# A change to a kernel

A Trainium2 kernel in raw Bass. Each change is traced through the code before it is run; then its result is given, and at the end why.

## The inputs

From the reference program:

~~~python
kernel_name = 'mk_gnn_preln_d4_gnn_r32_b2fad2'
~~~

The reference program's inputs, by name, type and shape:

~~~text
x: float32 [3125, 128]
src: int32 [50000]
dst: int32 [50000]
edge_attr_16: float32 [50000, 16]
edge_type_500: int32 [50000]
L0_gnn_lin_w: float32 [3, 128, 128]
L0_gnn_edge_w1: float32 [3, 16, 128]
L0_gnn_edge_b1: float32 [3, 128]
L0_gnn_edge_w2: float32 [3, 128, 128]
L0_gnn_edge_b2: float32 [3, 128]
L0_gnn_bias: float32 [3, 128]
L0_gnn_ln_w: float32 [3, 128]
L0_gnn_ln_b: float32 [3, 128]
L1_gnn_W_neigh: float32 [128, 128]
L1_gnn_b_neigh: float32 [128]
L1_gnn_W_edge: float32 [128, 256]
L1_gnn_b_edge: float32 [128]
L1_gnn_W_lin: float32 [128, 256]
L1_gnn_b_lin: float32 [128]
L2_gnn_w_m1: float32 [256, 128]
L2_gnn_b_m1: float32 [128]
L2_gnn_w_m2: float32 [128, 128]
L2_gnn_b_m2: float32 [128]
L2_gnn_w_u1: float32 [256, 128]
L2_gnn_b_u1: float32 [128]
L2_gnn_w_u2: float32 [128, 128]
L2_gnn_b_u2: float32 [128]
L2_gnn_gamma: float32 [128]
L2_gnn_beta: float32 [128]
L3_gnn_rel_emb: float32 [500, 128]
L3_gnn_W_neighbor: float32 [128, 128]
L3_gnn_loop_weight: float32 [128, 128]
~~~

## The kernel

This version passes the check below. Parts that the changes do not touch are left out, as marked.

~~~python
from contextlib import ExitStack
import numpy as np
import concourse.bass as bass
from concourse import mybir
F32 = mybir.dt.float32
I32 = mybir.dt.int32
BF16 = mybir.dt.bfloat16
ALU = mybir.AluOpType
ACT = mybir.ActivationFunctionType
AX = mybir.AxisListType
D = 128
N = 3125
E = 50000
DE = 16
NRELS = 500
LAYERS = 3
EPS = 1e-5
NB = -(-N // 128)
NP = NB * 128
CB = 5
CH = NB // CB
CW = CB * 128
U = 8
H = U // 2
ITERS = -(-E // (128 * U))
TILES = ITERS * U
HALVES = 2 * ITERS
WIN = 128
TB = 4
TR = NRELS // TB
MS = 2 * D + 1
NACC = 4
DUMP = NP
WEIGHTS = ["lin0", "lin1", "lin2", "ew0", "ew1", "ew2", "neigh", "edge_a", "edge_b", "l1_a", "l1_b",
           "m1_a", "m1_b", "m2", "u1_a", "u1_b", "u2", "neighbor", "loop"]
ROWS = ["lnw0", "lnw1", "lnw2", "lnb0", "lnb1", "lnb2", "bias0", "bias1", "bias2", "eb0", "eb1", "eb2",
        "b_neigh", "b_edge", "b_lin", "b_m1", "b_m2", "b_u1", "b_u2", "gamma", "beta"]
class Count:
    def __init__(self, by=1, start=1):
        self.by, self.start, self.n, self.var = by, start, 0, None
    def enter(self, var, per, first=0):
        self.var, self.per, self.first, self.n0 = var, per, first, self.n
    def leave(self, trips):
        assert self.n - self.n0 == self.per, (self.n, self.n0, self.per)
        self.n, self.var = self.n0 + self.per * trips, None
    def next(self, back=0):
        self.n += 1
        return self.now(back)
    def now(self, back=0):
        k = self.start + self.by * (self.n - back)
        if self.var is None:
            return k
        per = self.by * self.per
        return self.var * per + (k - self.first * per)
def build(nc, x_in, src_in, dst_in, typ_in, srcrow_in, dstrow_in, dstgrp_in, ea_in, w_in, w1_in, rows_in, cols_in, rel_in, relblk_in, out):
    ctx = ExitStack()
    with ctx:
        def sb(name, shape, dt=F32):
            return ctx.enter_context(nc.sbuf_tensor(name, shape, dt))
        def sem(name):
            return ctx.enter_context(nc.semaphore(name))
        def dram(name, shape, dt=F32):
            return nc.dram_tensor(name, shape, dt, kind="Internal").ap()
# ... lines 64 to 70 left out
        acc = sb("acc", [128, 2, NP])
# ... lines 72 to 103 left out
        before = sb("before", [128, 2, H])
# ... lines 105 to 109 left out
        base_row, unfit = sb("base_row", [1, HALVES], I32), sb("unfit", [1, 1])
        general = sb("general", [1, 1], I32)
# ... lines 112 to 129 left out
        ps = ctx.enter_context(nc.psum_tensor("ps", [128, 4096], F32))
# ... lines 131 to 141 left out
        ea_h = [sem(f"ea_h{k}") for k in range(2)]
        drow_in = [sem(f"drow_in{k}") for k in range(2)]
        win_in = [sem(f"win_in{k}") for k in range(2)]
        flag_made = sem("flag_made")
        passed = sem("passed")
        stored = sem("stored")
        consts = sem("consts")
        dve_c = sem("dve_c")
        act_c = sem("act_c")
        pool_c = sem("pool_c")
        hot = sem("hot")
        deg_mm = sem("deg_mm")
        seg = sem("seg")
        ps_full = sem("ps_full")
        zmm = sem("zmm")
        relu = sem("relu")
        msg_s = sem("msg_s")
        full = sem("full")
        pe_n = sem("pe_n")
        act_n = sem("act_n")
        dve_n = sem("dve_n")
        eq_s, diff_s, abs_s, mrg, summed, where = (sem(n) for n in ("eq_s", "diff_s", "abs_s", "mrg", "summed", "where"))
        W = {n: wts[:, k, :] for k, n in enumerate(WEIGHTS)}
        def row(name, blocks=CB):
            k = ROWS.index(name)
            return rows[:, k:k + 1, :].to_broadcast([128, blocks, D])
        def row1(name):
            return rows[:, ROWS.index(name), :]
        def blk(c):
            return bass.ds(c * CB, CB)
        def nodes(c):
            return bass.ds(c * CW, CW)
# ... lines 174 to 177 left out
        BANKS = [(k, min(512, NP - k)) for k in range(0, NP, 512)]
        def ln_dve(t):
            return [t + "." + k for k in ("st", "mv", "ve", "r0", "r1", "r2", "r3", "r4", "co")]
        def ln_act(t):
            return [t + ".sd", t + ".out"]
        def gcn(last):
            return {
                "pe": ["ta", "mb", "tr"] + (["mm", "mz"] if last else ["mm"]),
                "act": ["sa", "sb"] + ln_act("n") + (ln_act("m") + ["hT"] if last else ["hT", "tab"]),
                "dve": ["c0", "c1", "c2", "c3", "c4"] + ln_dve("n") + ["w", "b"]
                + (["xn", "xw"] + ln_dve("m") + ["hn", "kp", "zs"] if last else ["hd"]),
            }
        STEPS = {
# ... lines 191 to 205 left out
        PHASES = list(STEPS)
        STEP0 = 32
        done_in = {e: [] for e in ("pe", "act", "dve")}
        def at(e, ph, c, name, back=0):
            names = STEPS[ph][e]
            before = sum(CH * len(STEPS[p][e]) for p in PHASES[:PHASES.index(ph)])
            return c * len(names) + (STEP0 + before + names.index(name) + 1 - back * len(names))
        def end(e, ph):
            return at(e, ph, CH - 1, STEPS[ph][e][-1])
        step_sem = {"pe": pe_n, "act": act_n, "dve": dve_n}
        def tick(e, ph, name, ins):
            assert name == STEPS[ph][e][len(done_in[e]) % len(STEPS[ph][e])], (e, ph, name)
            done_in[e].append(name)
            ins.then_inc(step_sem[e], 1)
        def phase_over(e, ph):
            assert done_in[e] == STEPS[ph][e], (e, ph)
            done_in[e].clear()
        STORES = {"start": 1, "gcn0": 1, "gcn1": 1, "gcn2": 1, "sage": 2, "mlp": 1, "rel": 1}
        def stored_at(ph, c, k=0, back=0):
            before = sum(CH * STORES[p] for p in PHASES[:PHASES.index(ph)])
            return c * STORES[ph] + (1 + before + k + 1 - back * STORES[ph])
        def all_stored(ph):
            return stored_at(ph, CH - 1, STORES[ph] - 1)
        GRP_CHAIN = 10
        DEG_CHAIN = 23
        DEG_READY = DEG_CHAIN
        PASSES = ["gcn0", "gcn1", "gcn2", "sage", "mlp", "rel"]
        GCN = PASSES[0:3]
        USED_IN = {
            "oh_made": GCN + ["mlp", "rel"],
            "z_made": GCN + ["sage", "mlp"],
            "relu_made": GCN + ["mlp"],
            "seg_made": GCN + ["mlp", "rel"],
            "win_added": GCN + ["mlp", "rel"],
            "ohT_made": ["sage", "mlp"],
            "mix_made": ["mlp"],
            "own_out": ["sage"],
            "typ_made": ["rel"],
# ... lines 244 to 246 left out
        half_sem = {n: sem(n) for n in USED_IN}
        def half(name, p, i, hf, back=0):
            return i * 2 + (hf + HALVES * USED_IN[name].index(p) + 3 - back)
        def dma_half(p, passes, i):
            return i * 16 + 16 * (ITERS * passes.index(p) + 1)
        def after_half(i, hf):
            return (i, 1) if hf == 0 else (i + 1, 0)
        ps_w = [ps[:, 1024 * k:1024 * k + 1024].rearrange("p (a k) -> p a k", a=2)[:, :, 0:WIN] for k in range(2)]
        ps_zh = [ps[:, 2048 + 512 * k:2560 + 512 * k] for k in range(2)]
        ps_c = [ps[0:TR, 3072 + 512 * k:3584 + 512 * k] for k in range(2)]
        def is_general(eng):
            eng.wait_ge(flag_made, 1)
            return eng.value_load(general[0:1, 0:1], min_val=0, max_val=1)
        def iterations(eng, body):
            with eng.Fori(0, ITERS - 1) as i:
                body(i, False)
            body(ITERS - 1, True)
        block = ctx.enter_context(nc.Block())
        @block.sync
        def _(sp):
            sp.sem_inc(stored, 1)
            sp.dma_start(grp_i, dstgrp_in).then_inc(in_small, 16)
            for k, (dst, src) in enumerate(((src_i, src_in), (dst_i, dst_in), (typ_i, typ_in))):
# ... lines 270 to 289 left out
            def store_table(ph, dst, src, e, name):
                with sp.Fori(0, CH) as c:
                    sp.wait_ge(step_sem[e], at(e, ph, c, name))
                    sp.dma_start(dst[:, blk(c), :], src[:, :, :]).then_inc(store, 16)
                    sp.wait_ge(store, (stored_at(ph, c) - 1) * 16)
                    sp.sem_inc(stored, 1)
            zc = Count()
            def load_ea(layer):
                with sp.Fori(0, TILES) as t:
                    zc.enter(t, 1)
                    sp.wait_ge(zmm, zc.next(back=1))
                    sp.dma_start(ea_t[0:DE + 1, :], ea_in[:, bass.ds(t * 128, 128)]).then_inc(ea_in_s, 16)
                zc.leave(TILES)
            def load_ea_halves(p):
                def body(i, last):
                    for hf in range(2):
                        sp.wait_ge(half_sem["z_made"], half("z_made", p, i, hf, back=2))
                        sp.dma_start(ea_r[0:DE + 1, hf, :], ea_in[:, bass.ds((i * U + hf * H) * 128, H * 128)])\
                          .then_inc(ea_h[hf], 16)
                iterations(sp, body)
            def load_windows(p):
                table = tab_a if p == "sage" else tab_b
                def body(i, last):
                    _, first = nc.values_load_multi_w_load_instructions(
                        base_row[0:1, bass.ds(i * 2, 2)], engines=[mybir.EngineType.SP], min_val=0, max_val=NP - WIN)
                    for hf in range(2):
                        tile = i * U + hf * H
                        sp.wait_ge(half_sem["ohT_made"], half("ohT_made", p, i, hf, back=2))
                        sp.dma_start(drow[:, hf, :], dstrow_in[:, bass.ds(tile * 128, H * 128)]
                                     .to_broadcast([128, H * 128])).then_inc(drow_in[hf], 16)
                        sp.wait_ge(half_sem["z_made"], half("z_made", p, i, hf, back=2))
                        sp.dma_start(win[:, hf, :], table[bass.ds(first[hf], WIN), :]).then_inc(win_in[hf], 16)
                        if p == "sage":
                            load_srow(i, hf)
                iterations(sp, body)
            def load_srow(i, hf):
                tile = i * U + hf * H
                sp.wait_ge(eq_s, i * 2 + (hf + 1))
                sp.dma_start(srow[:, hf, :], srcrow_in[:, bass.ds(tile * 128, H * 128)]
                             .to_broadcast([128, H * 128])).then_inc(srow_in[hf], 16)
# ... lines 330 to 345 left out
            for k in range(NACC):
                sp.wait_ge(added[k], 32 * ITERS)
            with sp.Fori(0, CH) as c:
                sp.wait_ge(pe_n, at("pe", "sage", c, "tb", back=1))
# ... lines 350 to 353 left out
                    sp.wait_ge(step_sem[e], at(e, "sage", c, name))
# ... lines 355 to 362 left out
            store_table("rel", out_rows, tb, "dve", "c2")
            sp.wait_ge(store, (all_stored("rel") - 1) * 16)
        @block.gpsimd
        def _(pool):
            pool.sem_inc(pool_c, 1)
            pool.iota(iota_i[:, :], pattern=[[1, NP]], base=0, channel_multiplier=0).then_inc(consts, 1)
            pool.memset(ident[:, :], 0.0).then_inc(consts, 1)
            pool.memset(lower[:, :], 1.0).then_inc(consts, 1)
# ... lines 371 to 385 left out
            copies, segs = Count(), Count()
            def gather(g, table, index, signal):
                pool.indirect_dma_start(g, None, table, bass.IndirectOffsetOnAxis(ap=index, axis=0)).then_inc(signal, 16)
            def gather_pass(ph, second):
                pool.wait_ge(stored, all_stored(ph))
                with pool.Fori(0, TILES) as t:
                    copies.enter(t, 2)
                    segs.enter(t, 1)
                    pool.wait_ge(seg, segs.next(back=1))
                    pool.tensor_copy(col[:, 0, 0, 0:1], src_i[:, bass.ds(t, 1)]).then_inc(pool_c, 1)
                    other = src_i if second is None else second[1]
                    copies.next()
                    pool.tensor_copy(col[:, 0, 1, 0:1], other[:, bass.ds(t, 1)]).then_inc(pool_c, 1)
                    pool.wait_ge(pool_c, copies.next())
                    pool.sem_inc(passed, 1)
# ... lines 401 to 405 left out
            def gather_half(p, i, hf, free):
                free(i, hf)
                pool.tensor_copy(col[:, hf, 0, :], src_i[:, bass.ds(i * U + hf * H, H)]).then_inc(pool_c, 1)
                pool.wait_ge(pool_c, i * 2 + (hf + HALVES * PASSES.index(p) + 2))
                pool.sem_inc(passed, 1)
                for j in range(H):
                    gather(g_a[:, hf * H + j, :], tab_a, col[:, hf, 0, j:j + 1], fa_in[hf * H + j])
            def gather_windows(p, ph):
                pool.wait_ge(stored, all_stored(ph))
                reader = {"mlp": "mix_made"}.get(p, "seg_made")
                def free(i, hf):
                    pool.wait_ge(half_sem[reader], half(reader, p, i, hf, back=2))
                def body(i, last):
                    for hf in range(2):
                        gather_half(p, i, hf, free)
                iterations(pool, body)
# ... lines 422 to 430 left out
            pool.wait_ge(zeroed, 16 * NACC * (NB + 1))
            def gathers(i, hf, first):
                r0, tile = hf * H, i * U + hf * H
                if not first:
                    pool.wait_ge(mrg, i * 2 + hf - 1 + 1)
                pool.tensor_copy(col[:, hf, 0, :], src_i[:, bass.ds(tile, H)]).then_inc(pool_c, 1)
                copies.next()
                pool.tensor_copy(col[:, hf, 1, :], dst_i[:, bass.ds(tile, H)]).then_inc(pool_c, 1)
                pool.wait_ge(pool_c, copies.next())
                pool.sem_inc(passed, 1)
                for j in range(H):
                    gather(g_a[:, r0 + j, :], tab_a, col[:, hf, 0, j:j + 1], ga_in[r0 + j])
                    gather(msg[:, r0 + j, 0:D], tab_a, col[:, hf, 1, j:j + 1], gb_in[r0 + j])
            def scatters(i, hf, first=False):
                pool.wait_ge(where, i * 2 + hf + 2)
                pool.wait_ge(summed, i * 2 + hf + 2)
                for j in range(H):
                    if not first:
                        pool.wait_ge(added[j], i * 32 + 16 * hf)
                    pool.sem_inc(passed, 1)
                    pool.indirect_dma_start(acc_d[j], bass.IndirectOffsetOnAxis(ap=where_i[:, hf, j:j + 1], axis=0),
                                            sums[:, hf * H + j, :], None, compute_op=ALU.add).then_inc(added[j], 16)
            def diffs_done(i, hf):
                pool.wait_ge(diff_s, i * 2 + hf)
# ... lines 455 to 482 left out
        def _(dve):
# ... lines 484 to 492 left out
            def link(ins):
                ins.then_inc(dve_c, 1)
                dve.wait_ge(dve_c, chain.next())
# ... lines 496 to 509 left out
            link(dve.tensor_copy(dst_f[:, :], dst_i[:, :]))
            link(dve.tensor_copy(typ_f[:, :], typ_i[:, :]))
            link(dve.tensor_scalar(lo_i[:, :], dst_i[:, :], 127, None, ALU.bitwise_and))
            link(dve.tensor_scalar(hi_i[:, :], dst_i[:, :], 7, None, ALU.logical_shift_right))
            link(dve.tensor_copy(lo_f[:, :], lo_i[:, :]))
            link(dve.tensor_copy(hi_f[:, :], hi_i[:, :]))
            dve.wait_ge(grp_back, 16)
            link(dve.tensor_copy(base_row[:, :], grp_bc[0:1, :, 0]))
            link(dve.tensor_reduce(unfit[:, :], grp_bc[0:1, :, 1], AX.X, ALU.max))
            link(dve.tensor_copy(general[:, :], unfit[:, :]))
            link(dve.tensor_tensor(rel_dst[:, :].rearrange("p (g h) -> p g h", h=H),
                                   dst_f[:, :].rearrange("p (g h) -> p g h", h=H),
                                   grp_bc[:, :, 0:1].to_broadcast([128, HALVES, H]), ALU.subtract))
            link(dve.tensor_scalar(first_p[:, :], grp_bc[:, :, 0], iota_p[:, 0:1], None, ALU.add))
            dve.sem_inc(flag_made, 1)
            hots = Count()
            with dve.Fori(0, ITERS) as i:
                dve.wait_ge(deg_mm, i + 1)
                for hot_rows, part, width in ((oh_lo, lo_f, 128), (oh_hi, hi_f, NB)):
# ... lines 529 to 531 left out
            hots.n += 2 * ITERS
            dve.wait_ge(deg_mm, ITERS + 2)
            link(dve.tensor_copy(deg[:, :], ps[:, 0:NB]))
            link(dve.tensor_scalar(small[:, 0, :], deg[:, :], 1.0, None, ALU.max))
# ... lines 536 to 547 left out
            def step(ph, name, ins):
                tick("dve", ph, name, ins)
            def after(ph, c, name):
                dve.wait_ge(dve_n, at("dve", ph, c, name))
            def ln(ph, c, t, src):
                for k in range(CB):
                    last = dve.bn_stats(stats[:, k, :], src[:, k, :])
                step(ph, t + ".st", last)
                after(ph, c, t + ".st")
                dve.sem_inc(passed, 1)
                for k in range(CB):
                    last = dve.bn_aggr(mv[:, k, :], stats[:, k, :])
                step(ph, t + ".mv", last)
                after(ph, c, t + ".mv")
                step(ph, t + ".ve", dve.tensor_scalar(lns[:, 0, :], mv[:, :, 1], EPS, None, ALU.add))
                dve.wait_ge(act_n, at("act", ph, c, t + ".sd"))
                step(ph, t + ".r0", dve.reciprocal(lns[:, 2, :], lns[:, 1, :]))
                after(ph, c, t + ".r0")
                step(ph, t + ".r1", dve.tensor_tensor(lns[:, 3, :], lns[:, 2, :], lns[:, 2, :], ALU.mult))
                after(ph, c, t + ".r1")
                step(ph, t + ".r2", dve.tensor_tensor(lns[:, 3, :], lns[:, 3, :], lns[:, 0, :], ALU.mult))
                after(ph, c, t + ".r2")
                step(ph, t + ".r3", dve.tensor_scalar(lns[:, 3, :], lns[:, 3, :], -0.5, 1.5, ALU.mult, ALU.add))
                after(ph, c, t + ".r3")
                step(ph, t + ".r4", dve.tensor_tensor(lns[:, 4, :], lns[:, 2, :], lns[:, 3, :], ALU.mult))
                after(ph, c, t + ".r4")
                step(ph, t + ".co", dve.scalar_tensor_tensor(out=lns[:, 5, :], in0=mv[:, :, 0], scalar=-1.0,
                                                             in1=lns[:, 4, :], op0=ALU.mult, op1=ALU.mult))
            def per_node(v, c):
                return v[:, blk(c)].unsqueeze(2).to_broadcast([128, CB, D])
            def psv(p):
                return p.rearrange("p (b f) -> p b f", f=D)
            def affine(ph, c, w, b):
                dve.wait_ge(act_n, at("act", ph, c, "n.out"))
                step(ph, "w", dve.tensor_tensor(hh[:, :, :], hh[:, :, :], row(w), ALU.mult))
                after(ph, c, "w")
                step(ph, "b", dve.tensor_tensor(hh[:, :, :], hh[:, :, :], row(b), ALU.add))
                after(ph, c, "b")
            def add_to_x(ph, c, src):
                after(ph, c, "xn")
                step(ph, "xw", dve.tensor_scalar(x[:, blk(c), :], src[:, :, :], 1.0, None, ALU.mult))
# ... lines 589 to 598 left out
            def one_hot_pass(mix=None):
                with dve.Fori(0, TILES) as t:
                    hots.enter(t, 1)
                    segs.enter(t, 1)
                    dve.wait_ge(seg, segs.next(back=1))
                    dve.tensor_scalar(big[:, :], iota[:, :], dst_f[:, bass.ds(t, 1)], None, ALU.is_equal).then_inc(hot, 1)
                    hots.next()
                    if mix is not None:
                        mixes.enter(t, 1)
                        loads.enter(t, 1)
                        dve.wait_ge(ga_in[0], loads.next())
                        dve.wait_ge(gb_in[0], 16 * t + 16 * mix[1])
                        dve.tensor_tensor(mix[0], g_a[:, 0, :], msg[:, 0, 0:D], ALU.add).then_inc(msg_s, 1)
                        mixes.next()
                hots.leave(TILES)
                segs.leave(TILES)
                if mix is not None:
                    mixes.leave(TILES)
                    loads.leave(TILES)
            segs, mixes, loads = Count(), Count(), Count(by=16, start=0)
            unfitting = is_general(dve)
            def bases(i):
                _, first = nc.values_load_multi_w_load_instructions(
                    base_row[0:1, bass.ds(i * 2, 2)], engines=[mybir.EngineType.DVE], min_val=0, max_val=NP - WIN)
                return first
            def one_hot_half(p, i, hf):
                dve.wait_ge(half_sem["seg_made"], half("seg_made", p, i, hf, back=2))
                dve.tensor_tensor(oh[:, hf, :, :], iota[:, 0:WIN].unsqueeze(1).to_broadcast([128, H, WIN]),
                                  rel_dst[:, bass.ds(i * U + hf * H, H)].unsqueeze(2).to_broadcast([128, H, WIN]),
                                  ALU.is_equal).then_inc(half_sem["oh_made"], 1)
            def one_hot_T_half(p, i, hf):
                dve.wait_ge(drow_in[hf], dma_half(p, ["sage", "mlp"], i))
                dve.wait_ge(half_sem["z_made"], half("z_made", p, i, hf, back=2))
                dve.tensor_scalar(ohT[:, hf, :], drow[:, hf, :], first_p[:, bass.ds(i * 2 + hf, 1)], None, ALU.is_equal)\
                   .then_inc(half_sem["ohT_made"], 1)
            def add_window(p, i, hf, first, parts):
                dve.wait_ge(half_sem["seg_made"], half("seg_made", p, i, hf))
                dve.wait_ge(half_sem["win_added"], half("win_added", p, i, hf, back=1))
                there = acc[:, 0:parts, bass.ds(first, WIN)]
                dve.tensor_tensor(there, there, ps_w[hf][:, 0:parts, :], ALU.add).then_inc(half_sem["win_added"], 1)
            def clear_acc(parts, readers):
                readers()
                link(dve.memset(acc[:, 0:parts, :], 0.0))
            def window_pass(p, parts, readers, before_add=None, first_too=None):
                clear_acc(parts, readers)
                one_hot_half(p, 0, 0)
                if first_too is not None:
                    first_too(p, 0, 0)
                def body(i, last):
                    first = bases(i)
                    for hf in range(2):
                        if not (last and hf):
                            one_hot_half(p, *after_half(i, hf))
                            if first_too is not None:
                                first_too(p, *after_half(i, hf))
                        if before_add is not None:
                            before_add(p, i, hf)
                        add_window(p, i, hf, first[hf], parts)
                iterations(dve, body)
            def mix_half(p, i, hf):
                for j in range(H):
                    dve.wait_ge(fa_in[hf * H + j], dma_half(p, PASSES, i))
                dve.wait_ge(half_sem["z_made"], half("z_made", p, i, hf))
                dve.wait_ge(half_sem["relu_made"], half("relu_made", p, i, hf, back=2))
                dve.tensor_tensor(diff[:, hf, :, :], g_a[:, hf * H:hf * H + H, :],
                                  ps_zh[hf].rearrange("p (j f) -> p j f", j=H), ALU.add)\
                   .then_inc(half_sem["mix_made"], 1)
            def types_half(p, i, hf):
                dve.wait_ge(half_sem["cnt_made"], half("cnt_made", p, i, hf, back=2))
                dve.tensor_tensor(oh_typ[:, hf, :, :], iota[:, 0:NRELS].unsqueeze(1).to_broadcast([128, H, NRELS]),
                                  typ_f[:, bass.ds(i * U + hf * H, H)].unsqueeze(2).to_broadcast([128, H, NRELS]),
                                  ALU.is_equal)
                dve.wait_ge(half_sem["oh_made"], half("oh_made", p, i, hf))
                dve.tensor_copy(oh16[:, hf, :, :], oh[:, hf, :, :]).then_inc(half_sem["typ_made"], 1)
            for layer in range(LAYERS):
                ph = f"gcn{layer}"
                loads.n += TILES
                with dve.If(unfitting == 0):
                    window_pass(f"gcn{layer}", 2, lambda: None if layer == 0 else
                                dve.wait_ge(act_n, end("act", f"gcn{layer - 1}")))
                with dve.Else():
                    one_hot_pass()
                    one_hot_pass()
                with dve.Fori(0, CH) as c:
                    dve.wait_ge(pe_n, at("pe", ph, c, "ta"))
                    dve.wait_ge(pe_n, at("pe", ph, c, "tr", back=1))
                    step(ph, "c0", dve.tensor_tensor(o[:, :, :], psv(ps_t), per_node(dis, c), ALU.mult))
                    if layer == LAYERS - 1:
                        dve.wait_ge(stored, stored_at(ph, c, back=1))
# ... lines 688 to 715 left out
            def edge_half(i, hf, prior, windows, last):
# ... lines 717 to 720 left out
                dve.wait_ge(srow_in[hf], i * 16 + 16)
                dve.wait_ge(mrg, i * 2 + hf + 0 if prior else 1)
                dve.tensor_tensor(eq[:, hf, :, :], srow[:, hf, :].rearrange("p (j k) -> p j k", j=H),
                                  here.unsqueeze(2).to_broadcast([128, H, 128]), ALU.is_equal).then_inc(eq_s, 1)
# ... lines 725 to 733 left out
                dve.tensor_tensor(where_i[:, hf, :], bsel[:, hf, 2, :], here, ALU.add).then_inc(where, 1)
                dve.wait_ge(abs_s, i * 2 + hf + 0 if prior else 1)
                if windows:
                    for j in range(H):
                        dve.wait_ge(fa_in[hf * H + j], dma_half("sage", PASSES, i))
                    dve.wait_ge(half_sem["own_out"], half("own_out", "sage", i, hf))
                    other = ps_zh[hf].rearrange("p (j f) -> p j f", j=H)
                else:
                    for j in range(H):
                        dve.wait_ge(ga_in[hf * H + j], (LAYERS * TILES * 16 if hf * H + j == 0 else 0) + 16 + i * 16)
                        dve.wait_ge(gb_in[hf * H + j], i * 16 + 16)
                    other = msg[:, r, 0:D]
                dve.tensor_tensor(diff[:, hf, :, :], g_a[:, r, :], other, ALU.subtract).then_inc(diff_s, 1)
            def lchain(i, ins):
                ins.then_inc(dve_c, 1)
                dve.wait_ge(dve_c, chain.next())
            def sage_pass(windows):
                edge_half(0, 0, False, windows, False)
                edge_half(0, 1, False, windows, False)
                with dve.Fori(1, ITERS - 1) as i:
                    chain.enter(i, 10, 1)
                    edge_half(i, 0, True, windows, False)
                    edge_half(i, 1, True, windows, False)
                chain.leave(ITERS - 2)
                edge_half(ITERS - 1, 0, True, windows, False)
                edge_half(ITERS - 1, 1, True, windows, True)
# ... lines 760 to 795 left out
                ln(ph, c, "m", ta)
                dve.wait_ge(act_n, at("act", ph, c, "m.out"))
                step(ph, "kp", dve.tensor_scalar(keep[:, blk(c), :], hh[:, :, :], 1.0, None, ALU.mult))
                dve.wait_ge(pe_n, at("pe", ph, c, "mq"))
                step(ph, "tq", dve.tensor_tensor(ta[:, :, :], psv(ps_m), row("b_m1"), ALU.add))
            phase_over("dve", ph)
            loads.n += ITERS
            gb0 = ITERS + 1
            with dve.If(unfitting == 0):
                one_hot_T_half("mlp", 0, 0)
                def ohT_next(p, i, hf):
                    if not (isinstance(i, int) and (i, hf) == (0, 0)):
                        one_hot_T_half(p, i, hf)
                window_pass("mlp", 1, lambda: None, mix_half, ohT_next)
            with dve.Else():
                one_hot_pass((diff[:, 0, 0, :], gb0))
            ph = "mlp"
            with dve.Fori(0, CH) as c:
                dve.wait_ge(pe_n, at("pe", ph, c, "mu"))
                dve.wait_ge(pe_n, at("pe", ph, c, "ml", back=1))
                step(ph, "ua", dve.tensor_tensor(hT[:, :], side_fm[:, nodes(c)], ps_m, ALU.add))
                dve.wait_ge(pe_n, at("pe", ph, c, "my"))
                step(ph, "y", dve.tensor_tensor(o[:, :, :], row("b_u2"), psv(ps_o), ALU.add))
                after(ph, c, "y")
                ln(ph, c, "n", o)
                affine(ph, c, "gamma", "beta")
                step(ph, "hb", dve.tensor_tensor(ta[:, :, :], hh[:, :, :], keep[:, blk(c), :], ALU.add))
                after(ph, c, "hb")
                step(ph, "xn", dve.tensor_tensor(tb[:, :, :], ta[:, :, :], x[:, blk(c), :], ALU.add))
                add_to_x(ph, c, tb)
                ln(ph, c, "m", tb)
            phase_over("dve", ph)
            with dve.If(unfitting == 0):
                window_pass("rel", 1, lambda: dve.wait_ge(pe_n, end("pe", "mlp")), None, types_half)
            with dve.Else():
                one_hot_pass((zf[:, :], gb0 + TILES))
            ph = "rel"
            with dve.Fori(0, CH) as c:
                dve.wait_ge(pe_n, at("pe", ph, c, "mn"))
                step(ph, "c0", dve.tensor_tensor(o[:, :, :], psv(ps_o), per_node(norm, c), ALU.mult))
                after(ph, c, "c0")
                step(ph, "c1", dve.tensor_tensor(ta[:, :, :], o[:, :, :], side[:, blk(c), :], ALU.add))
                after(ph, c, "c1")
# ... lines 839 to 843 left out
        def _(act):
# ... lines 845 to 849 left out
            def step(ph, name, ins):
                tick("act", ph, name, ins)
            def copy(ph, name, dst, src):
                step(ph, name, act.activation(dst, src, ACT.Copy))
            def ln(ph, c, t, src, func, again=None):
                act.wait_ge(dve_n, at("dve", ph, c, t + ".ve"))
                step(ph, t + ".sd", act.activation(lns[:, 1, :], lns[:, 0, :], ACT.Sqrt))
                act.wait_ge(dve_n, at("dve", ph, c, t + ".co"))
                if again is not None:
                    again(c)
                for k in range(CB):
                    last = act.activation(hh[:, k, :], src[:, k, :], func, scale=lns[:, 4, k:k + 1],
                                          bias=lns[:, 5, k:k + 1])
                step(ph, t + ".out", last)
            def turned(ph, c, name, pe_name, free):
                act.wait_ge(pe_n, at("pe", ph, c, pe_name))
                act.wait_ge(pe_n, free)
                copy(ph, name, hT[:, :], ps_h)
# ... lines 868 to 870 left out
            with act.Fori(0, CH) as c:
                ln(ph, c, "m", ta, ACT.Relu, lambda c: act.wait_ge(dve_n, at("dve", "start", c, "hd", back=1)))
                turned(ph, c, "hT", "tr", at("pe", ph, c, "mm", back=1))
                act.wait_ge(pe_n, at("pe", ph, c, "mm"))
# ... lines 875 to 878 left out
            def sums_out(k):
                act.wait_ge(ps_full, fulls.next())
                act.activation(acc[:, k, 0:NP], ps[:, 0:NP], ACT.Copy).then_inc(full, 1)
            unfitting = is_general(act)
            def relu_halves(p):
                def body(i, last):
                    for hf in range(2):
                        if p == "mlp":
                            act.wait_ge(half_sem["mix_made"], half("mix_made", p, i, hf))
                            message = diff[:, hf, :, :]
                        else:
                            act.wait_ge(half_sem["z_made"], half("z_made", p, i, hf))
                            message = ps_zh[hf].rearrange("p (j f) -> p j f", j=H)
                        act.wait_ge(half_sem["seg_made"], half("seg_made", p, i, hf, back=2))
                        act.activation(zr[:, hf, :, :], message, ACT.Relu).then_inc(half_sem["relu_made"], 1)
                iterations(act, body)
            def sums_are_in(p, increments):
                act.wait_ge(half_sem["win_added"], half("win_added", p, ITERS - 1, 1))
                act.sem_inc(full, increments)
            for layer in range(LAYERS):
# ... lines 899 to 914 left out
                with act.Fori(0, CH) as c:
# ... lines 916 to 920 left out
                    if layer < LAYERS - 1:
                        ln(ph, c, "n", o, ACT.Identity, lambda c: act.wait_ge(dve_n, at("dve", ph, c, "hd", back=1)))
                        turned(ph, c, "hT", "tr", at("pe", ph, c, "mm", back=1))
                        act.wait_ge(pe_n, at("pe", ph, c, "mm"))
                        act.wait_ge(stored, stored_at(ph, c, back=1))
                        copy(ph, "tab", tb[:, :, :].rearrange("p b f -> p (b f)"), ps_o)
                    else:
                        ln(ph, c, "n", o, ACT.Identity, lambda c: act.wait_ge(pe_n, at("pe", ph, c, "tr", back=1)))
                        ln(ph, c, "m", ta, ACT.Relu)
                        turned(ph, c, "hT", "tr", at("pe", ph, c, "mz", back=1))
# ... lines 931 to 948 left out
            def sage_pass(windows):
                edge_half(0, 0, False, windows)
                edge_half(0, 1, False, windows)
                with act.Fori(1, ITERS) as i:
                    edge_half(i, 0, True, windows)
                    edge_half(i, 1, True, windows)
# ... lines 955 to 996 left out
                def hh_free(c):
                    act.wait_ge(stored, stored_at("mlp", c, back=1))
                    act.wait_ge(pe_n, at("pe", "mlp", c, "tr", back=1))
# ... lines 1000 to 1007 left out
            def counts_out(i, last):
                for hf in range(2):
                    act.wait_ge(half_sem["cnt_made"], half("cnt_made", "rel", i, hf))
                    act.wait_ge(half_sem["seg_made"], half("seg_made", "rel", i, hf, back=2))
                    act.activation(cnts[:, hf, :, :], ps_c[hf].rearrange("p (b k) -> p b k", b=TB), ACT.Copy)\
                       .then_inc(half_sem["cnt_out"], 1)
# ... lines 1014 to 1025 left out
        def _(pe):
# ... lines 1027 to 1031 left out
            def step(ph, name, ins):
                tick("pe", ph, name, ins)
            def open_sums(banks):
                for k, width in banks:
                    pe.matmul(ps[:, k:k + width], zeros[:, 0:128], zeros[:, 0:width], start=True, stop=False,
                              skip_group_check=True)
            def close_sums(banks):
                for k, width in banks:
                    last = pe.matmul(ps[:, k:k + width], zeros[:, 0:128], zeros[:, 0:width], start=False, stop=True,
                                     skip_group_check=True)
                return last
# ... lines 1043 to 1056 left out
            def turn(ph, c, name, dst, src):
                for k in range(CB):
                    last = pe.transpose(dst[:, k * 128:k * 128 + 128], src(k), ident[:, :])
                step(ph, name, last)
            def by_rows(ph, name, dst, parts):
                for k in range(CB):
                    for n, (lhs, w) in enumerate(parts):
                        last = pe.matmul(dst[:, k * 128:k * 128 + 128], lhs[:, k * 128:k * 128 + 128], W[w],
                                         start=(n == 0), stop=(n == len(parts) - 1))
                step(ph, name, last)
            def hh_blk(k):
                return hh[:, k, :]
            def o_blk(k):
                return o[:, k, :]
            def add_tile(message):
                for k, width in BANKS:
                    last = pe.matmul(ps[:, k:k + width], message, big[:, k:k + width], start=False, stop=False,
                                     skip_group_check=True)
                last.then_inc(seg, 1)
            def sum_pass(message, came):
                open_sums(BANKS)
                with pe.Fori(0, TILES) as t:
                    hots.enter(t, 1)
                    pe.wait_ge(hot, hots.next())
                    came(t)
                    add_tile(message)
                hots.leave(TILES)
                close_sums(BANKS).then_inc(ps_full, 1)
# ... lines 1085 to 1094 left out
            def mlp_half(p, i, hf):
                pe.wait_ge(ea_h[hf], dma_half(p, GCN, i))
                pe.wait_ge(half_sem["relu_made"], half("relu_made", p, i, hf, back=2))
                for j in range(H):
                    last = pe.matmul(ps_zh[hf][:, 128 * j:128 * j + 128], ea_r[:, hf, 128 * j:128 * j + 128],
                                     w1[:, GCN.index(p), :], start=True, stop=True)
                last.then_inc(half_sem["z_made"], 1)
            def own_half(p, i, hf):
                pe.wait_ge(win_in[hf], dma_half(p, ["sage", "mlp"], i))
                pe.wait_ge(half_sem["ohT_made"], half("ohT_made", p, i, hf))
                if p == "sage":
                    pe.wait_ge(half_sem["own_out"], half("own_out", p, i, hf, back=2))
                    pe.wait_ge(diff_s, i * 2 + hf) if not isinstance(i, int) or i else None
                else:
                    pe.wait_ge(half_sem["mix_made"], half("mix_made", p, i, hf, back=2))
                for j in range(H):
                    last = pe.matmul(ps_zh[hf][:, 128 * j:128 * j + 128], ohT[:, hf, 128 * j:128 * j + 128],
                                     win[:, hf, :], start=True, stop=True)
                last.then_inc(half_sem["z_made"], 1)
            def seg_half(p, i, hf):
                pe.wait_ge(half_sem["win_added"], half("win_added", p, i, hf, back=2))
                pe.wait_ge(half_sem["oh_made"], half("oh_made", p, i, hf))
                if p != "mlp":
                    for j in range(H):
                        pe.wait_ge(fa_in[hf * H + j], dma_half(p, PASSES, i))
                        last = pe.matmul(ps_w[hf][:, 0, :], g_a[:, hf * H + j, :], oh[:, hf, j, :],
                                         start=(j == 0), stop=(j == H - 1 and p != "rel"))
# ... lines 1122 to 1132 left out
            def count_half(p, i, hf):
                pe.wait_ge(half_sem["typ_made"], half("typ_made", p, i, hf))
                pe.wait_ge(half_sem["cnt_out"], half("cnt_out", p, i, hf, back=2))
                for b in range(TB):
                    for j in range(H):
                        last = pe.matmul(ps_c[hf][:, 128 * b:128 * b + 128], oh_typ[:, hf, j, TR * b:TR * b + TR],
                                         oh16[:, hf, j, :], start=(j == 0), stop=(j == H - 1))
                last.then_inc(half_sem["cnt_made"], 1)
            def window_pass(p, ahead, then):
                ahead(p, 0, 0)
                def body(i, last):
                    for hf in range(2):
                        if not (last and hf):
                            ahead(p, *after_half(i, hf))
                        then(p, i, hf)
                iterations(pe, body)
            full_n = 1
            for layer in range(LAYERS):
                pe.wait_ge(act_n, end("act", PHASES[layer]))
                pe.wait_ge(dve_n, end("dve", PHASES[layer]))
                if layer:
                    pe.wait_ge(full, full_n)
                def gathered(t):
                    loads.enter(t, 1)
                    pe.wait_ge(ga_in[0], loads.next())
                def through_mlp(t):
                    relus.enter(t, 1)
                    zin.enter(t, 1)
                    pe.wait_ge(ea_in_s, zin.next())
                    pe.matmul(ps_z, ea_t[:, :], w1[:, layer, :], start=True, stop=True).then_inc(zmm, 1)
                    pe.wait_ge(relu, relus.next())
# ... lines 1164 to 1175 left out
                with pe.Fori(0, CH) as c:
# ... lines 1177 to 1179 left out
                    pe.wait_ge(act_n, at("act", ph, c, "sb"))
                    pe.wait_ge(dve_n, at("dve", ph, c, "zs" if layer == LAYERS - 1 else "c4", back=1))
                    by_rows(ph, "mb", ps_m, [(s_b, f"ew{layer}")])
                    if layer < LAYERS - 1:
# ... lines 1184 to 1197 left out
                phase_over("pe", ph)
            pe.wait_ge(act_n, end("act", "gcn2"))
            pe.wait_ge(dve_n, end("dve", "gcn2"))
            def edge_half(i, hf, prior, windows=False):
                if windows:
                    pe.wait_ge(summed, i * 2 + (hf + 1))
# ... lines 1204 to 1221 left out
            ph = "sage"
            pe.wait_ge(summed, ITERS * 2 + 1)
            with pe.Fori(0, CH) as c:
                pe.wait_ge(dve_n, at("dve", ph, c, "s2"))
# ... lines 1226 to 1246 left out
            phase_over("pe", ph)
            pe.wait_ge(act_n, end("act", "sage"))
            pe.wait_ge(dve_n, end("dve", "sage"))
            def through_relu(t):
                relus.enter(t, 1)
                pe.wait_ge(relu, relus.next())
# ... lines 1253 to 1281 left out
            phase_over("pe", ph)
            pe.wait_ge(act_n, end("act", "mlp"))
            pe.wait_ge(dve_n, end("dve", "mlp"))
            def mixed(t):
                mixes.enter(t, 1)
                pe.wait_ge(msg_s, mixes.next())
# ... lines 1288 to 1301 left out
def kernel(**inputs):
# ... lines 1303 to 1306 left out
    def edges(a):
        return np.concatenate([a, np.full(TILES * 128 - E, N, a.dtype)])
# ... lines 1309 to 1341 left out
    args = {k: nc.dram_tensor(k, v.shape, mybir.dt.from_np(v.dtype), kind="ExternalInput").ap() for k, v in arrays.items()}
    out = nc.dram_tensor("out", (NP, D), F32, kind="ExternalOutput").ap()
# ... lines 1344 to 1347 left out
~~~

## The check

Each version is built for the chip and then run in the instruction-level simulator with its race detector on. The run must end, and the outputs must be finite and agree with the reference within bounds. A version can fail by a data race, a semaphore race, a deadlock, NaN or inf, wrong values, a read of memory that it has not written, or a refusal by the build. The simulator fills memory that was never written with NaN and refuses most reads of bytes that still belong to an earlier tile. The race detector takes semaphore waits and drains, with what follows from them, as order. Queue order serves between TensorE's matmuls and transposes, except in the row-tile case below; on another engine it does not order a compute instruction's write after an earlier compute instruction's read, whatever the distance. It also counts as data races, when nothing orders them, two engines on one PSUM bank and 32-partition quadrant, reads included; two matmuls from different row tiles of one tiling mode into one bank and quadrant; and two Pool instructions in which different Q7 cores both read or both write the same 16 partitions, the cores being counted from each operand's start partition. A wait on an engine's compute instruction covers its earlier compute instructions. Most reads of SBUF or PSUM bytes last written under another tensor's name are refused, padding included.

## Change 1, to the kernel above

~~~diff
--- before.py
+++ after.py
@@ -516,7 +516,7 @@
             dve.wait_ge(grp_back, 16)
             link(dve.tensor_copy(base_row[:, :], grp_bc[0:1, :, 0]))
             link(dve.tensor_reduce(unfit[:, :], grp_bc[0:1, :, 1], AX.X, ALU.max))
-            link(dve.tensor_copy(general[:, :], unfit[:, :]))
+            link(dve.tensor_scalar(general[:, :], unfit[:, :], 0.0, 1.0, ALU.mult, ALU.add))
             link(dve.tensor_tensor(rel_dst[:, :].rearrange("p (g h) -> p g h", h=H),
                                    dst_f[:, :].rearrange("p (g h) -> p g h", h=H),
                                    grp_bc[:, :, 0:1].to_broadcast([128, HALVES, H]), ALU.subtract))
~~~

### Trace

1. One hunk, in the VectorE block. `dve.tensor_copy(general[:, :], unfit[:, :])` becomes `dve.tensor_scalar(general[:, :], unfit[:, :], 0.0, 1.0, ALU.mult, ALU.add)`, still inside `link`. It reads `unfit` ([1, 1], F32) and writes `general` ([1, 1], I32), both SBUF. Semaphores touched: `dve_c` through `link`, and `flag_made` downstream. Indirectly it selects the arm of every `If(unfitting == 0)`.

2. Value. The instruction computes `unfit * 0.0 + 1.0`. Can `unfit` be non-finite? It is `tensor_reduce(unfit[:, :], grp_bc[0:1, :, 1], AX.X, ALU.max)`, a flag that the old line converted to an integer loaded with `min_val=0, max_val=1`. It is 0 or 1, so the result is 1.0, stored as integer 1, inside the bounds of `value_load`.

3. Legality. An F32 input with an I32 output and arithmetic ops: the printed `dve.tensor_tensor(where_i[:, hf, :], bsel[:, hf, 2, :], here, ALU.add)` looks similar, but the dtype of `where_i` is left out. The Trainium skill, "VectorE: DVE Perf Modes", says the engine computes in fp32 and converts integers, exactly below 2^24; 1 qualifies. Both scalars are immediates, both operands start at partition 0 and are 4-byte elements in SBUF.

4. Order of the new instruction. The previous `link` does `ins.then_inc(dve_c, 1)` and `dve.wait_ge(dve_c, chain.next())`, so the reduce is complete before `unfit` is read. One link replaces one link, so `chain` and `DEG_CHAIN = 23` are unchanged. The write to `general` completes at its own link wait; two links later comes `dve.sem_inc(flag_made, 1)`, and `is_general` does `eng.wait_ge(flag_made, 1)` before `value_load`.

5. Effect. Every engine now reads 1 and takes the `Else` arm. Which arm the original took depends on `dstgrp_in`, built in `kernel`, which is left out. If the flag was already 1, nothing changes. If it was 0, the general arms run for the first time under the check, so they are traced below.

6. Sizes. NB = 25, NP = 3200, ITERS = ceil(50000/1024) = 49, TILES = 392. `BANKS` is six widths of 512 and one of 128 at 3072: banks 0 to 6. `ps_z` is defined in lines left out, so its bank cannot be placed.

7. One-hot handshake. `Count` starts at 1; `segs.next(back=1)` in the first pass gives t + 1. At t = 0 the wait is `seg >= 1`, the initial value that `start=1` assumes; the seeding lines are left out. At t = 200 it is 201, met after 200 `last.then_inc(seg, 1)`, so the write to `big` follows the matmuls of tile 199 that read it. At t = 391 it is 392; the second pass opens at 393, after tile 391. TensorE reads `big` only after `pe.wait_ge(hot, hots.next())`. On VectorE `hots.n += 2 * ITERS` accounts for 98 earlier increments.

8. Gather buffers. In `gather_pass` the Pool overwrites `col` and regathers into `g_a[:, 0, :]` only after `pool.wait_ge(seg, segs.next(back=1))`. In the mixing passes VectorE reads `g_a` and `msg` before `msg_s`, which TensorE waits on (`mixed`, or through `relu`) before incrementing `seg`, so the regather follows those reads. The gathers of `gather_pass` themselves are left out.

9. DMA counts. With `Count(by=16, start=0)`, three `loads.n += TILES` give 1176 loads on `ga_in[0]`, 18816, which is the `LAYERS * TILES * 16` offset in `edge_half`. Sage waits 18832 at i = 0 and 19600 at i = 48. After `loads.n += ITERS`, n = 1225 and the mlp pass waits 16 * 1226 = 19616 at t = 0. For `gb_in[0]`, sage ends at 49 * 16 = 784; `gb0 = 50` gives 800 at t = 0 and 7056 at t = 391; the rel pass with `gb0 + TILES = 442` opens at 7072. Each count continues the previous one by 16, with one gather in flight per semaphore.

10. PSUM. Does `open_sums` overwrite banks still being read? For later layers `pe.wait_ge(full, full_n)` and the two `end(...)` waits precede it. The zero matmul with `start=True` covers each bank's full written width, so the later `start=False` matmuls add onto zeros. `sums_out` reads `ps[:, 0:NP]` after `act.wait_ge(ps_full, fulls.next())`, incremented by the last closing matmul; the Trainium skill, "TensorE: Matmul & The Clock Gate", says matmuls finish in program order. The wait between the two passes of one layer is left out.

11. Run length. Eight passes of 392 tiles with seven matmuls each is about 22,000 matmuls: longer, but every printed wait is reachable.

12. Weighing. The new instruction is legal, ordered and yields 1. The printed general arms have matching counts and read `dst_f` directly, with no window assumption. The riskiest access is the rewrite of `big` against TensorE's reads, closed by `dve.wait_ge(seg, segs.next(back=1))`. The residual risk is a race or a timeout in the unprinted parts of the `Else` arms. The printed lines point to a pass.

Verdict before the run: it passes the check (chance of passing: 77 in 100).

### Result

The version deadlocked.

~~~text
DeadlockException: Deadlock detected!
simulate(): machine quiescent with 10 timeline(s) still parked — deadlock:
  Core 0: DVE waits for an instruction of its own.
  The program has branches, so an instruction said to be still to come may never run.
  Core 0: DVE is stuck at I-3176 (TensorReduce, kernel.py:728): dve_c (Sem152) is 32 and must be >= 35. DVE I-3176 (TensorReduce, kernel.py:728) would add 1, but DVE is stuck at it; 30 more instructions would add to it.
  Core 0: SP is stuck at I-6451 (FusedRegOps, just before kernel.py:328): eq_s (Sem166) is 3 and must be >= 4. DVE I-3197 (TensorTensor, kernel.py:723) would add 1, but comes 11 instructions after I-3176, where DVE is stuck; 4 more instructions would add to it.
  Core 0: PE is stuck at I-5821 (EventSemaphore, just before kernel.py:1212): abs_s (Sem168) is 1 and must be >= 2. ACT I-4570 (Activation, kernel.py:942) would add 1, but comes 1 instruction after I-4569, where ACT is stuck; 3 more instructions would add to it.
  Core 0: PL is stuck at I-1451 (EventSemaphore, just before kernel.py:451): where (Sem171) is 1 and must be >= 2. DVE I-3184 (TensorTensor, kernel.py:734) would add 1, but comes 4 instructions after I-3176, where DVE is s
~~~

## Trying a fix

VectorE stops in its first sage half: `dve_c` is 32 and must be 35, short by 3. `clear_acc` links a memset, so each gcn `window_pass` advances `chain` once while the kernel is built. Those links stand only in the `If` arm; its `Else` runs two `one_hot_pass()` calls and never adds to `dve_c`. Forcing `general` to 1 skips three memsets, one per layer, yet the common count keeps them. The SP, PE and Pool waits on `eq_s`, `abs_s` and `where` follow from it; the Pool line is cut. Each gcn `Else` arm has to supply one increment, which keeps the `If` arm's memset wait intact. The mlp and rel `Else` arms lack one too, but no printed common link follows them, so nothing waits for it.

~~~diff
--- before.py
+++ after.py
@@ -678,4 +678,5 @@
                                 dve.wait_ge(act_n, end("act", f"gcn{layer - 1}")))
                 with dve.Else():
+                    dve.sem_inc(dve_c, 1)
                     one_hot_pass()
                     one_hot_pass()
~~~

Three layers supply the three missing increments, so the first sage wait sees 35. Each is issued on VectorE after the earlier links were waited for, so it should race with no earlier `dve_c` wait, and `chain` itself is untouched. The run had already passed the gcn general arms. The rest of sage and the mlp and rel `Else` arms now run for the first time, and their partly unprinted code may hide a second fault. Chance of passing: 69 in 100.

The patched version passed the check.

The run confirms that the three `dve_c` increments were what the sage pass lacked, and that the mlp and rel `Else` arms then run clean; it was not run on a chip. The patch cures the fault and gives up neither overlap nor any part of the change. That nothing waits for the increments still missing in those two arms was partly a guess at left-out lines; a common `link` added later would need them.

## Why change 1 failed

The rule comes from the code: `chain` is a Python `Count`, advanced while the program is built, whichever arm later runs. On the path that runs, a semaphore must therefore get the increments that each later wait on that path counts: with fewer the wait hangs, and with more it can pass too early. Equal increments in both arms are one way to keep this; the mlp and rel arms still differ, and no wait on the `Else` path counts the difference. The unchanged kernel passed because the `If` arm ran and supplied the increments. The wait is unsatisfiable by arithmetic, so a chip would hang too (not run).

The trace in hindsight. Step 4 closed the count with "One link replaces one link, so `chain` and `DEG_CHAIN = 23` are unchanged." That is true of the edited line and of the build-time count, but it does not show that every other `link` still executes. Step 5 noted that every engine "takes the `Else` arm", and steps 7 to 10 then traced only what that arm runs (`seg`, `hot`, `ga_in[0]`, `gb_in[0]`, `ps_full`). No step listed the increments lost with the skipped arm, though `window_pass`, `clear_acc` and `lchain` are all printed.

Step 11, "every printed wait is reachable", is false for the printed `dve.wait_ge(dve_c, chain.next())` once the sage pass reaches it. Step 12 placed the risk in unprinted lines, while the skipped increments are printed; the calls of `lchain` inside `edge_half` are left out. Its claim that the printed general arms have matching counts is false for `dve_c`; the patched version makes it true for the gcn layers. The counts of steps 6, 7 and 9 recount correctly.

To carry over. When a change forces the other arm of a run-time `If`, list every semaphore increment in the arm now skipped, helpers such as `link` included, and check whether a build-time counter that advanced for it sets a wait value after the branch.
